# A change to a kernel

A Trainium2 kernel in raw Bass. Each change is traced through the code before it is run; then its result is given, and at the end why.

## The inputs

From the reference program:

~~~python
kernel_name = 'mk_adaln_attn_ffn_d1_seqx_r8_e28fe4'
~~~

The reference program's inputs, by name, type and shape:

~~~text
x: float32 [8, 128, 512]
itok_B_3_7: int32 [8]
itok_B_0_23: int32 [8]
L0_cond_weight: float32 [8, 512, 512]
L0_attn_wq: float32 [512, 512]
L0_attn_wk: float32 [128, 512]
L0_attn_wv: float32 [128, 512]
L0_attn_wo: float32 [512, 512]
L0_cond2_W: float32 [512, 512]
L0_cond2_b: float32 [512]
L0_cond2_lora_As: float32 [32, 512, 16]
L0_cond2_lora_Bs: float32 [32, 16, 512]
L0_ffn_gate_q: int32 [1376, 512]
L0_ffn_gate_scale: float32 [1376]
L0_ffn_gate_A: float32 [512, 32]
L0_ffn_gate_B: float32 [32, 1376]
L0_ffn_up_q: int32 [1376, 512]
L0_ffn_up_scale: float32 [1376]
L0_ffn_up_A: float32 [512, 32]
L0_ffn_up_B: float32 [32, 1376]
L0_ffn_down_q: int32 [512, 1376]
L0_ffn_down_scale: float32 [512]
L0_ffn_down_A: float32 [1376, 32]
L0_ffn_down_B: float32 [32, 512]
~~~

## The kernel

This version passes the check below. Parts that the changes do not touch are left out, as marked.

~~~python
from contextlib import ExitStack
import concourse.bass as bass
from concourse import mybir
ALU = mybir.AluOpType
ACT = mybir.ActivationFunctionType
AX_X = mybir.AxisListType.X
F32 = mybir.dt.float32
F32R = mybir.dt.float32r
BF16 = mybir.dt.bfloat16
I32 = mybir.dt.int32
P = 128
H = 512
KB = H // P
B, S = 8, 128
HALVES = 2
NB = B // HALVES
T = NB * S
NH, NKV, HD = 32, 8, 16
GROUPS = NH // NKV
PAIRS = NKV // 2
QK_SCALE = HD ** -0.5
ADAPTERS, SLOTS, R2 = 8, 32, 16
R = 32
I_TILES = 11
IP = I_TILES * P
PROJ = 6
Q_ZERO, Q_STEP, LR_SCALE, LORA_SCALE = 7.5, 0.005, 0.02, 2.0
D_CHUNKS = (I_TILES + 1) // 2
W_CHUNKS = I_TILES + D_CHUNKS
U_CHUNKS = W_CHUNKS - I_TILES % 2
PROJ_BANK = (4, 5, 6, 7, 0, 2)
ROT = 1 + GROUPS
ST_BANK = (6, 7, 3)
LATE = D_CHUNKS - 3
LEAD = 10
ON = NB - 1 + GROUPS
ST_ORDER = [0, 2, 4, 6, 1, 3, 5, 7]
MASKED = -1e30
WARM = (8, 12, 12, 3, 2, 10)
def adaln_attn_ffn(nc, xT, ids, cond_w, proj_w, wo_w, c2_w, c2_b, c2_A, c2_B, gu_q, dn_q, scales,
                   gA, uA, gB, uB, dA, dB, rope_tab, causal, eye, key_rows, head_cols, out):
    with ExitStack() as ctx:
        def sb(name, shape, dt):
            return ctx.enter_context(nc.sbuf_tensor(name, shape, dt))
        def sem(name):
            return ctx.enter_context(nc.semaphore(name))
        bank = [ctx.enter_context(nc.psum_tensor(f"bank{k}", [P, T], F32)) for k in range(8)]
        projw = sb("projw", [P, 2, KB, PROJ * P], F32R)
        wow = sb("wow", [P, 2, KB, H], F32R)
        guA = sb("guA", [P, 2, KB, 4, R], F32R)
        guB = sb("guB", [P, 2, IP], F32R)
        dnA = sb("dnA", [P, I_TILES, 4, R], F32R)
        dnB = sb("dnB", [P, H], F32R)
        headsel = sb("headsel", [NH, NKV, P], F32R)
        rope = sb("rope", [P, 2, S], F32)
        maskq = sb("maskq", [P, NB * S], BF16)
        eyef = sb("eyef", [P, P], F32)
        eyeb = sb("eyeb", [P, P], BF16)
        keyrow = sb("keyrow", [P, 4], F32)
        headcol = sb("headcol", [NH, GROUPS], F32)
        headrow = sb("headrow", [NH, NKV], F32)
        ones2 = sb("ones2", [P, 2, 32], F32)
        scale = sb("scale", [P, 2 * I_TILES + KB], F32)
        bias2 = sb("bias2", [P, KB], F32)
        ids_sb = sb("ids_sb", [1, 2 * B], I32)
        xres = sb("xres", [P, KB, T], F32)
        with nc.sbuf_tensor("qlm0", [P, GROUPS, T], F32R) as qlm0:
            pass
        stage = sb("stage", [P, 4, 1024], F32)
        wf = sb("wf", [P, 2, 1024], F32R)
        vpad = sb("vpad", [P, NB, NKV, 32], F32)
        slots = sb("slots", [P, 8, T], F32)
        nrm = sb("nrm", [P, 2, T], F32)
        khi = sb("khi", [P, 2, T], F32R)
        mx = sb("mx", [P, 2, NKV, GROUPS], F32)
        loraA = sb("loraA", [P, NB, KB, R2], F32)
        loraB = sb("loraB", [P, H], F32)
        lorah = sb("lorah", [P, T], F32)
        xc = sb("xc", [P, 2, KB, T], F32R)
        with nc.sbuf_tensor("rawp", [P, KB, PROJ * P], F32) as raw_proj:
            pass
        arena = sb("arena", [P, 3 * 4096], F32R)
        att = xc
        qhh = arena[:, 0:4096].rearrange("p (t j n) -> p t j n", t=2, j=GROUPS)
        x1 = arena[:, 0:4096].rearrange("p (a k n) -> p a k n", a=2, k=KB)
        khl = arena[:, 4096:8192].rearrange("p (g n) -> p g n", g=NKV)
        ksel = arena[:, 8192:12288].rearrange("p (g n) -> p g n", g=NKV)
        xb = arena[:, 4096:8192].rearrange("p (a k n) -> p a k n", a=2, k=KB)
        w2 = arena[:, 8192:12288].rearrange("p (a k n) -> p a k n", a=2, k=KB)
        z = arena[:, 11264:12288].rearrange("p (w n) -> p w n", w=2)
        xcf = xc[:, :, :, :].rearrange("p a k n -> p (a k n)")
        stage_flat = stage[:, :, :].rearrange("p a n -> p (a n)")
        slots_flat = slots[:, :, :].rearrange("p a n -> p (a n)")
        adapter = [stage_flat[:, 0:2048], stage_flat[:, 2048:4096], slots_flat[:, 2048:4096], slots_flat[:, 0:2048]]
        raw_w2 = stage_flat[:, 0:2048].rearrange("p (k n) -> p k n", k=KB)
        raw_wo = stage_flat[:, 2048:4096].rearrange("p (k n) -> p k n", k=KB)
        raw_B = stage_flat[:, 2048:2048 + IP]
        raw_dB = stage_flat[:, 2048 + IP:2048 + IP + H]
        raw_dA = stage_flat[:, 2048 + IP:2048 + IP + I_TILES * R].rearrange("p (n r) -> p n r", r=R)
        raw_guA = stage_flat[:, 2048:3072].rearrange("p (w k c r) -> p w k c r", w=2, k=KB, c=4)
        U_SLOT = (2, 3, 6, 7)
        R_SLOT = (2, 4, 5, 6, 7)
        kdup = (slots[:, 3, :], nrm[:, 1, :])
        qlm = (qlm0[:, :, :], wf[:, :, :].rearrange("p a n -> p (a n)").rearrange("p (j n) -> p j n", j=GROUPS))
        def hid(n, part):
            if n < 4:
                return xcf[:, 1024 * n + 512 * part:1024 * n + 512 * part + 512]
            at = (1024 * (n - 4) if n < 8 else 8192 + 1024 * (n - 8)) + 512 * part
            return arena[:, at:at + 512]
        def f(ap):
            return ap.bitcast(F32)
        def wi(m):
            return (m + 2) % 4
        wi_uses = [len([m for m in range(W_CHUNKS) if wi(m) == s]) for s in range(4)]
        def wait_convert(eng, i, m):
            s = wi(m)
            eng.wait_ge(s_wi[s], 16 * (i * wi_uses[s] + m // 4 + 1))
            if 2 <= m < I_TILES + 2:
                eng.wait_ge(s_gu, i * I_TILES + m - 1)
            elif m >= I_TILES + 2:
                eng.wait_ge(s_dn, i * D_CHUNKS + m - I_TILES - 1)
        s_wi = [sem(f"s_wi{n}") for n in range(4)]
        s_gu = sem("s_gu")
        s_dn = sem("s_dn")
        s_wc = [sem(f"s_wc{n}") for n in range(NB)]
        s_x = [sem(f"s_xin{n}") for n in range(NB)]
        s_ids = sem("s_ids")
        s_rawp = [sem(f"s_rawp{n}") for n in range(KB)]
        s_condb = sem("s_condb")
        s_w2raw = sem("s_w2raw")
        s_raw = [sem(f"s_raw{n}") for n in range(4)]
        s_c2 = sem("s_c2")
        s_zeros = sem("s_zeros")
        s_la = sem("s_la")
        s_lb = sem("s_lb")
        s_reshi = sem("s_reshi")
        s_reslo = sem("s_reslo")
        s_w2lo = sem("s_w2lo")
        s_w2hi = sem("s_w2hi")
        s_wf = sem("s_wf")
        s_wfu = sem("s_wfu")
        s_hlo = sem("s_hlo")
        s_t = sem("s_t")
        s_y = sem("s_y")
# ... lines 145 to 205 left out
        def _(sp):
            def load_adapter(i, b):
                a = sp.value_load(ids_sb[0:1, i * NB + b:i * NB + b + 1], min_val=0, max_val=ADAPTERS - 1)
                sp.dma_start(adapter[b], cond_w[bass.ds(a, 1)].rearrange("a p n -> p (a n)")).then_inc(s_wc[b], 16)
            def load_x(i):
                for b in range(NB):
                    sp.dma_start(xres[:, :, S * b:S * b + S], xT[i, :, :, S * b:S * b + S]).then_inc(s_x[b], 16)
# ... lines 213 to 215 left out
            for i in range(HALVES):
# ... lines 217 to 238 left out
                def load_w2():
                    sp.wait_ge(s_ST, (i + 1) * 8 * NB)
                    sp.dma_start(stage_flat[:, 0:2048], c2_w).then_inc(s_w2raw, 16)
# ... lines 242 to 253 left out
                for m in range(W_CHUNKS):
                    s = wi(m)
                    if m < 2:
                        sp.wait_ge(s_condb, i * (NB - 1) + 2)
                    elif m < 4:
                        sp.wait_ge(s_w2lo, i * KB + KB)
                        sp.wait_ge(s_w2hi, i * KB + KB)
                    else:
                        sp.wait_ge(s_wf, i * W_CHUNKS + m - 3)
                        sp.wait_ge(s_wfu, i * U_CHUNKS + m - 3)
                    n = 512 if m == W_CHUNKS - 1 and I_TILES % 2 else 1024
                    src = gu_q[m] if m < I_TILES else dn_q[m - I_TILES, :, 0:n]
                    sp.dma_start(stage[:, s, 0:n].bitcast(I32), src).then_inc(s_wi[s], 16)
# ... lines 267 to 284 left out
        def _(act):
# ... lines 286 to 289 left out
            def project_hi(k):
                act.wait_ge(s_rawp[k], 16)
                nc.scalar.activation(projw[:, 0, k, :], raw_proj[:, k, :], ACT.Copy).then_inc(s_projhi, 1)
            def resident_hi(r):
                act.wait_ge(s_raw[r], 16 if r == 0 else 32)
                if r == 0:
                    nc.scalar.activation(wow[:, 0, :, :], raw_wo, ACT.Copy).then_inc(s_reshi, 1)
                elif r == 1:
                    nc.scalar.activation(guB[:, 0, :], raw_B, ACT.Copy).then_inc(s_reshi, 1)
                    nc.scalar.activation(dnB[:, :], raw_dB, ACT.Copy).then_inc(s_reshi, 1)
                elif r == 2:
                    nc.scalar.activation(guB[:, 1, :], raw_B, ACT.Copy).then_inc(s_reshi, 1)
                    for c in (0, 1, 3):
# ... lines 303 to 305 left out
            for i in range(HALVES):
# ... lines 307 to 315 left out
                def k_hi(t):
                    act.wait_ge(s_kdup[t], 32 * (i + 1))
                    nc.scalar.activation(khi[64:128, t, :], kdup[t][64:128, :], ACT.Copy).then_inc(s_khi, 1)
                def k_masked(t):
                    act.wait_ge(s_klo, i * 2 + t + 1)
                    for g in range(4):
                        nc.scalar.activation(khl[:, 4 * t + g, :], kdup[t], ACT.Copy,
                                             scale=keyrow[:, g:g + 1]).then_inc(s_km, 1)
                def q_hi(j):
                    act.wait_ge(s_rope, i * GROUPS + j + 1)
                    if i == 0 and j == 0:
                        act.wait_ge(s_projlo, KB)
                    for t in range(2):
                        for r in (t, 1 - t):
                            nc.scalar.activation(qhh[64 * r:64 * r + 64, t, j, :], slots[64 * t:64 * t + 64, 4 + j, :],
                                                 ACT.Copy).then_inc(s_qhi, 1)
# ... lines 332 to 337 left out
                nc.scalar.activation(nrm[:, 0, :], bank[PROJ_BANK[-1]][:, :], ACT.Copy).then_inc(s_vT, 1)
                for j in range(1, GROUPS):
                    q_hi(j)
                def attention_hi(b):
                    act.wait_ge(s_on, i * ON + b + 1)
                    nc.scalar.activation(att[:, 0, :, S * b:S * b + S],
                                         nrm[:, b % 2, :].rearrange("p (j n) -> p j n", j=GROUPS),
                                         ACT.Copy).then_inc(s_ahi, 1)
                for b in range(NB):
# ... lines 347 to 352 left out
                    if b:
                        attention_hi(b - 1)
                    if i == 0 and b < 3:
                        resident_hi(b)
                b = NB - 1
                for j in range(GROUPS):
                    act.wait_ge(s_on, i * ON + b + j + 1)
                    nc.scalar.activation(att[:, 0, j, S * b:S * b + S], nrm[:, b % 2, S * j:S * j + S],
# ... lines 361 to 369 left out
                def convert(m):
                    if m == W_CHUNKS - 1 and I_TILES % 2:
                        return
                    wait_convert(act, i, m)
                    nc.scalar.activation(wf[:, m % 2, 512:1024], stage[:, wi(m), 512:1024].bitcast(I32), ACT.Copy,
                                         bias=-Q_ZERO).then_inc(s_wfu, 1)
# ... lines 376 to 381 left out
                def tanh(n):
                    act.wait_ge(s_g, i * I_TILES + n + 1)
                    nc.scalar.activation(slots[:, 4 + n % 2, :], slots[:, n % 2, :], ACT.Tanh,
                                         scale=0.5).then_inc(s_th, 1)
                def hidden_hi(n):
                    act.wait_ge(s_h, i * I_TILES + n + 1)
                    nc.scalar.activation(hid(n, 0), slots[:, U_SLOT[n % 4], :], ACT.Copy).then_inc(s_hhi, 1)
# ... lines 389 to 410 left out
        def _(pool):
# ... lines 412 to 419 left out
            def resident_lo(r):
                sub = nc.gpsimd.tensor_tensor
                pool.wait_ge(s_reshi, (1, 3, 7, 8)[r])
                if r == 0:
                    sub(wow[:, 1, :, :], raw_wo, f(wow[:, 0, :, :]), ALU.subtract).then_inc(s_reslo, 1)
                elif r == 1:
                    pool.wait_ge(s_alo, 1)
                    sub(guB[96:128, 0, :], raw_B[96:128], f(guB[96:128, 0, :]), ALU.subtract).then_inc(s_reslo, 1)
                    sub(dnB[96:128, :], raw_dB[96:128], f(dnB[96:128, :]), ALU.subtract).then_inc(s_reslo, 1)
                    pool.wait_ge(s_reslo, 3)
                elif r == 2:
                    pool.wait_ge(s_alo, 2)
                    sub(guB[96:128, 1, :], raw_B[96:128], f(guB[96:128, 1, :]), ALU.subtract).then_inc(s_reslo, 1)
# ... lines 433 to 436 left out
            for i in range(HALVES):
                def rotate(t):
                    x, sw = slots[:, R_SLOT[t], :], slots[:, t % 2, :]
                    pool.wait_ge(s_sw, i * ROT + t + 1)
                    sw3 = sw.rearrange("p (b n) -> p b n", b=NB)
                    sin = rope[:, 1:2, :].broadcast_to([P, NB, S])
                    nc.gpsimd.tensor_tensor(sw3, sw3, sin, ALU.mult).then_inc(s_sin, 1)
                    pool.wait_ge(s_sin, i * GROUPS + t)
                    pool.wait_ge(s_cos, i * ROT + t + 1)
                    nc.gpsimd.tensor_tensor(x, x, sw, ALU.add).then_inc(s_rope, 1)
# ... lines 447 to 456 left out
                def attention_lo(b):
                    pool.wait_ge(s_ahi, i * ON + b + 1)
                    nc.gpsimd.tensor_tensor(att[:, 1, :, S * b:S * b + S],
                                            nrm[:, b % 2, :].rearrange("p (j n) -> p j n", j=GROUPS),
                                            f(att[:, 0, :, S * b:S * b + S]), ALU.subtract).then_inc(s_alo, 1)
                for b in range(NB):
                    for n in range(NKV):
                        pool.wait_ge(s_exp, i * 32 + 8 * b + n + 1)
                        p = slots[:, n, :].rearrange("p (j q) -> p j q", j=GROUPS)
                        nc.gpsimd.affine_select(out=p, in_=p, compare_op=ALU.is_ge, fill=0.0, base=0,
                                                pattern=[[0, GROUPS], [1, S]],
                                                channel_multiplier=-1).then_inc(s_p, 1)
                    if b:
                        attention_lo(b - 1)
                    if i == 0 and b < 3:
                        resident_lo(b)
                b = NB - 1
                for j in range(GROUPS):
                    pool.wait_ge(s_ahi, i * ON + b + j + 1)
                    nc.gpsimd.tensor_tensor(att[:, 1, j, S * b:S * b + S], nrm[:, b % 2, S * j:S * j + S],
# ... lines 477 to 490 left out
                                            ALU.subtract).then_inc(s_hlo, 1)
        @block.vector
        def _(dve):
            dve.wait_ge(s_const, 16 * 7)
            nc.vector.tensor_scalar(scale[:, :], scale[:, :], Q_STEP, None, ALU.mult).then_inc(s_init, 1)
            nc.vector.tensor_copy(eyeb[:, :], eyef[:, :]).then_inc(s_init, 1)
            nc.vector.tensor_reduce(headrow[:, :], eyef[0:NH, 0:NH].rearrange("h (g j) -> h g j", j=GROUPS),
                                    AX_X, ALU.max).then_inc(s_headrow, 1)
            dve.wait_ge(s_headrow, 1)
            nc.vector.tensor_copy(headsel[:, :, :], headrow[:, :].rearrange("h (g o) -> h g o", o=1)
                                  .broadcast_to([NH, NKV, P])).then_inc(s_init, 1)
            def project_lo(k):
                dve.wait_ge(s_projhi, k + 1)
                nc.vector.tensor_tensor(projw[:, 1, k, :], raw_proj[:, k, :], f(projw[:, 0, k, :]),
                                        ALU.subtract).then_inc(s_projlo, 1)
            for i in range(HALVES):
                if i == 0:
                    project_lo(0)
                for k in range(KB):
                    dve.wait_ge(s_xchi, i * KB + k + 1)
                    nc.vector.tensor_tensor(xc[:, 1, k, :], bank[k][:, :], f(xc[:, 0, k, :]),
                                            ALU.subtract).then_inc(s_xclo, 1)
                if i == 0:
                    for k in range(1, KB):
                        project_lo(k)
                def rotate(t):
                    ps = bank[PROJ_BANK[t]]
                    dve.wait_ge(s_proj, i * PROJ + t + 1)
                    if t == 2:
                        dve.wait_ge(s_krope, i + 1)
                    if t >= 3:
                        dve.wait_ge(s_rope, i * GROUPS + t - 2)
                    nc.vector.stream_shuffle(slots[:, t % 2, :], ps[:, :],
                                             [16 * (p // 16) + (p + 8) % 16 for p in range(32)]).then_inc(s_sw, 1)
                    cos = rope[:, 0:1, :].broadcast_to([P, NB, S])
                    nc.vector.tensor_tensor(slots[:, R_SLOT[t], :].rearrange("p (b n) -> p b n", b=NB),
                                            ps[:, :].rearrange("p (b n) -> p b n", b=NB), cos,
                                            ALU.mult).then_inc(s_cos, 1)
                def rotate_k():
                    x, sw = slots[:, R_SLOT[0], :], slots[:, 0, :]
                    sw3 = sw.rearrange("p (b n) -> p b n", b=NB)
                    dve.wait_ge(s_sw, i * ROT + 1)
                    nc.vector.tensor_tensor(sw3, sw3, rope[:, 1:2, :].broadcast_to([P, NB, S]),
                                            ALU.mult).then_inc(s_ksin, 1)
                    dve.wait_ge(s_ksin, i + 1)
                    dve.wait_ge(s_cos, i * ROT + 1)
                    nc.vector.tensor_tensor(x, x, sw, ALU.add).then_inc(s_krope, 1)
                def k_lo(t):
                    dve.wait_ge(s_khi, i * 2 + t + 1)
                    nc.vector.tensor_tensor(kdup[t][64:128, :], kdup[t][64:128, :], f(khi[64:128, t, :]),
                                            ALU.subtract).then_inc(s_klo, 1)
                def q_lo(j):
                    dve.wait_ge(s_qhi, i * 16 + 4 * j + 3)
                    for t in range(2):
                        nc.vector.tensor_tensor(qlm[t][0:64, j, :], slots[64 * t:64 * t + 64, 4 + j, :],
                                                f(qhh[64 * t:64 * t + 64, t, j, :]), ALU.subtract).then_inc(s_qlo, 1)
                def maxima(s):
                    b, j, t = s // 8, s % 8 // 2, s % 2
                    dve.wait_ge(s_S, i * 32 + s + 1)
                    nc.vector.tensor_reduce(mx[:, b % 2, 4 * t:4 * t + 4, j],
                                            bank[4 + s % 2][:, :].rearrange("p (g k) -> p g k", g=4),
                                            AX_X, ALU.max).then_inc(s_max, 1)
                def store_shift(b):
                    dve.wait_ge(s_mT, i * NB + b + 1)
                    mt = bank[2][0:NH, 0:S].rearrange("h (o q) -> h o q", o=1).broadcast_to([NH, GROUPS, S])
                    sel = headcol[:, :].rearrange("h (j o) -> h j o", o=1).broadcast_to([NH, GROUPS, S])
                    for t in range(2):
                        nc.vector.tensor_tensor(qlm[t][64:64 + NH, :, S * b:S * b + S], mt, sel,
                                                ALU.mult).then_inc(s_shift, 1)
                def reciprocal(b, j):
                    if j == 0:
                        dve.wait_ge(s_pused, i * 8 + 2 * b + 2)
                        if b >= 2:
                            dve.wait_ge(s_alo, i * ON + b - 1)
                    nc.vector.reciprocal(nrm[:, b % 2, S * j:S * j + S], bank[1][:, S * j:S * j + S]).then_inc(s_rec, 1)
                def normalise(b):
                    dve.wait_ge(s_rec, i * 16 + 4 * b + 4)
                    nc.vector.tensor_tensor(nrm[:, b % 2, :], bank[0][:, :], nrm[:, b % 2, :],
                                            ALU.mult).then_inc(s_on, 1)
                rotate(0)
                rotate_k()
                rotate(1)
                rotate(2)
                k_lo(0)
                k_lo(1)
                rotate(3)
                rotate(4)
                q_lo(0)
                maxima(0)
                maxima(1)
                q_lo(1)
                maxima(2)
                maxima(3)
                q_lo(2)
                maxima(4)
                maxima(5)
                maxima(6)
                maxima(7)
                q_lo(3)
                store_shift(0)
                dve.wait_ge(s_vtr, i + 1)
                vt = bank[3][:, :].rearrange("p (b m c d) -> p b m c d", b=NB, m=PAIRS, c=2)
                vp = vpad[:, :, :, :].rearrange("p b (m c) n -> p b m c n", c=2)
                for c in range(2):
                    nc.vector.tensor_copy(vp[:, :, :, c, 16 * c:16 * c + 16], vt[:, :, :, c, :]).then_inc(s_v, 1)
                for s in range(8, 32):
                    b, n = s // 8, (s - LEAD) % 8
                    maxima(s)
                    if (s - LEAD) // 8 >= 1 and s >= LEAD:
                        if n < 4:
                            reciprocal((s - LEAD) // 8 - 1, n)
                        elif n == 4:
                            normalise((s - LEAD) // 8 - 1)
                    if s >= 16 and (s - LEAD) % 8 == 7:
                        store_shift((s - LEAD + 1) // 8)
                store_shift(NB - 1)
                for j in range(GROUPS):
                    reciprocal(NB - 2, j)
                normalise(NB - 2)
                b = NB - 1
                for j in range(GROUPS):
                    reciprocal(b, j)
                    dve.wait_ge(s_rec, i * 16 + 4 * b + j + 1)
                    nc.vector.tensor_tensor(nrm[:, b % 2, S * j:S * j + S], bank[0][:, S * j:S * j + S],
                                            nrm[:, b % 2, S * j:S * j + S], ALU.mult).then_inc(s_on, 1)
                for k in range(KB):
                    dve.wait_ge(s_wo, i * KB + k + 1)
                    nc.vector.tensor_tensor(xres[:, k, :], bank[4 + k][:, :], xres[:, k, :],
                                            ALU.add).then_inc(s_x1, 1)
                for b in range(NB):
                    dve.wait_ge(s_lh, i * NB + b + 1)
                    nc.vector.tensor_scalar(lorah[32 * b:32 * b + R2, S * b:S * b + S],
                                            bank[4][32 * b:32 * b + R2, 0:S], LORA_SCALE, None,
                                            ALU.mult).then_inc(s_lhs, 1)
                for k in range(KB):
                    dve.wait_ge(s_xbhi, i * KB + k + 1)
                    nc.vector.scalar_tensor_tensor(out=xb[:, 1, k, :], in0=bank[k][:, :], scalar=bias2[:, k:k + 1],
                                                   in1=f(xb[:, 0, k, :]), op0=ALU.add,
                                                   op1=ALU.subtract).then_inc(s_xblo, 1)
                def low_rank(k, w, ps):
                    dve.wait_ge(s_zp, i * 3 + k + 1)
                    nc.vector.tensor_copy(z[:, w, :], ps[:, :]).then_inc(s_zhi, 1)
                    dve.wait_ge(s_zhi, i * 3 + k + 1)
                    nc.vector.tensor_tensor(z[R:2 * R, w, :], ps[R:2 * R, :], f(z[R:2 * R, w, :]),
                                            ALU.subtract).then_inc(s_z, 1)
                def convert(m):
                    wait_convert(dve, i, m)
                    nc.vector.tensor_scalar(wf[:, m % 2, 0:512], stage[:, wi(m), 0:512].bitcast(I32), -Q_ZERO, None,
                                            ALU.add).then_inc(s_wf, 1)
                def hidden(n):
                    g, u, th = slots[:, n % 2, :], slots[:, U_SLOT[n % 4], :], slots[:, 4 + n % 2, :]
                    dve.wait_ge(s_th, i * I_TILES + n + 1)
                    nc.vector.scalar_tensor_tensor(out=th, in0=th, scalar=1.0, in1=g, op0=ALU.add,
                                                   op1=ALU.mult).then_inc(s_h1, 1)
                    dve.wait_ge(s_h1, i * I_TILES + n + 1)
                    dve.wait_ge(s_u, i * I_TILES + n + 1)
                    nc.vector.scalar_tensor_tensor(out=u, in0=th, scalar=0.5, in1=u, op0=ALU.mult,
                                                   op1=ALU.mult).then_inc(s_h, 1)
                convert(0)
                convert(1)
                low_rank(0, 0, bank[5])
                low_rank(1, 1, bank[6])
                for n in range(I_TILES):
                    gl, ul = bank[4 * (n % 2) + 2], bank[4 * (n % 2) + 3]
                    g, u = slots[:, n % 2, :], slots[:, U_SLOT[n % 4], :]
                    convert(n + 2)
                    dve.wait_ge(s_tgu, i * 2 * I_TILES + 2 * n + 1)
                    nc.vector.scalar_tensor_tensor(out=g, in0=gl[:, :], scalar=LR_SCALE, in1=g, op0=ALU.mult,
                                                   op1=ALU.add).then_inc(s_g, 1)
                    dve.wait_ge(s_tgu, i * 2 * I_TILES + 2 * n + 2)
                    nc.vector.scalar_tensor_tensor(out=u, in0=ul[:, :], scalar=LR_SCALE, in1=u, op0=ALU.mult,
                                                   op1=ALU.add).then_inc(s_u, 1)
                    if n:
                        hidden(n - 1)
                hidden(I_TILES - 1)
                for m in range(I_TILES + 2, LATE + I_TILES + 1):
                    convert(m)
                low_rank(2, 0, bank[0])
                for m in range(LATE + I_TILES + 1, W_CHUNKS):
                    convert(m)
                for k in range(KB):
                    dve.wait_ge(s_dl, i * KB + k + 1)
                    nc.vector.scalar_tensor_tensor(out=slots[:, k, :], in0=bank[k][:, :], scalar=LR_SCALE,
                                                   in1=xres[:, k, :], op0=ALU.mult, op1=ALU.add).then_inc(s_t, 1)
                for k in range(KB):
                    dve.wait_ge(s_t, i * KB + k + 1)
                    dve.wait_ge(s_dno, i * KB + k + 1)
                    nc.vector.scalar_tensor_tensor(out=slots[:, k, :], in0=bank[4 + k][:, :],
                                                   scalar=scale[:, 2 * I_TILES + k:2 * I_TILES + k + 1],
                                                   in1=slots[:, k, :], op0=ALU.mult, op1=ALU.add).then_inc(s_y, 1)
        @block.tensor
        def _(pe):
            mm = nc.tensor.matmul
            def split3(ps, whi, wlo, xhi, xlo, start, stop):
                mm(ps, whi, xhi, start=start, stop=False)
                mm(ps, whi, xlo, start=False, stop=False)
                return mm(ps, wlo, xhi, start=False, stop=stop)
            def keep_warm(n, k):
                for _ in range(n):
                    mm(bank[k][:, :], eyeb[:, :], maskq[:, :], start=True, stop=True)
            pe.wait_ge(s_init, 3)
            keep_warm(WARM[0], 0)
            for i in range(HALVES):
                if i:
                    pe.wait_ge(s_t, i * KB)
                    keep_warm(WARM[1], 0)
                for b in range(NB):
                    pe.wait_ge(s_x[b], i * 16 + 16)
                    pe.wait_ge(s_wc[b], i * 16 + 16)
                    w = adapter[b].rearrange("p (k n) -> p k n", k=KB)
                    for o in range(KB):
                        for k in range(KB):
                            last = mm(bank[o][:, S * b:S * b + S], w[:, k, P * o:P * o + P],
                                      xres[:, k, S * b:S * b + S], start=(k == 0), stop=(k == KB - 1))
                        if b == NB - 1:
                            last.then_inc(s_cond, 1)
                    if b < NB - 1:
                        last.then_inc(s_condb, 1)
                def project(t, k):
                    last = split3(bank[PROJ_BANK[t]][:, :], projw[:, 0, k, P * t:P * t + P],
                                  projw[:, 1, k, P * t:P * t + P], xc[:, 0, k, :], xc[:, 1, k, :],
                                  k == 0, k == KB - 1)
                    if k == KB - 1:
                        last.then_inc(s_proj, 1)
                if i:
                    pe.wait_ge(s_y, i * KB)
                for k in range(KB):
                    pe.wait_ge(s_xclo, i * KB + k + 1)
                    if i == 0:
                        pe.wait_ge(s_projlo, k + 1)
                    for t in range(2):
                        project(t, k)
                def scores(s):
                    b, j, t = s // 8, s % 8 // 2, s % 2
                    ps = bank[4 + s % 2]
                    if b == 0:
                        pe.wait_ge(s_km, i * 8 + 4 * t + 4)
                        pe.wait_ge(s_qhi, i * 16 + 4 * j + 2 * t + 2)
                    if s >= 2:
                        pe.wait_ge(s_max, i * 32 + s - 1)
                    else:
                        pe.wait_ge(s_cos, i * ROT + 2)
                    mm(ps[:, :], eyeb[:, :], maskq[:, :], start=True, stop=False)
                    mm(ps[:, :], qhh[:, t, j, S * b:S * b + S], khl[:, 4 * t:4 * t + 4, S * b:S * b + S],
                       start=False, stop=True).then_inc(s_S, 1)
                def turn_max(b):
                    pe.wait_ge(s_max, i * 32 + 8 * b + 8)
                    if b:
                        pe.wait_ge(s_shift, 2 * (i * NB + b))
                    nc.tensor.transpose(bank[2][0:NH, 0:S], mx[:, b % 2, :, :].rearrange("p g j -> p (g j)"),
                                        eyef[:, :]).then_inc(s_mT, 1)
                def scores_turned(s):
                    b, g = s // 8, ST_ORDER[s % 8]
                    ps = bank[ST_BANK[s % 3]]
                    if b == 0:
                        pe.wait_ge(s_ksel[g // 4], i * 16 + 16)
                        pe.wait_ge(s_sel, (i + 1) * 16 * NB)
                        pe.wait_ge(s_qlo, i * 8 + 8)
                    if s == 2:
                        pe.wait_ge(s_v, i * 2 + 2)
                    if s % 8 == 0:
                        pe.wait_ge(s_shift, 2 * (i * NB + b + 1))
                    if s >= 3:
                        pe.wait_ge(s_exp, i * 32 + s - 2)
                    tokens = slice(S * b, S * b + S)
                    mm(ps[:, :], khl[:, g, tokens], qhh[:, g // 4, :, tokens], start=True, stop=False)
                    mm(ps[:, :], ksel[0:64 + NH, g, tokens], qlm[g // 4][0:64 + NH, :, tokens],
                       start=False, stop=True).then_inc(s_ST, 1)
                def values(b, c):
                    if c == 0 and b:
                        pe.wait_ge(s_on, i * ON + b)
                    pe.wait_ge(s_p, i * 32 + 8 * b + 4 * c + 4)
                    for m in range(PAIRS):
                        mm(bank[0][32 * m:32 * m + 32, :], vpad[:, b, 2 * m + c, :], slots[:, 4 * c + m, :],
                           start=(c == 0), stop=(c == 1), tile_position=(0, 32 * m))
                    for m in range(PAIRS):
                        last = mm(bank[1][32 * m:32 * m + 32, :], ones2[:, c, :], slots[:, 4 * c + m, :],
                                  start=(c == 0), stop=(c == 1), tile_position=(0, 32 * m))
                    last.then_inc(s_pused, 1)
                for t in range(2, PROJ):
                    for k in range(KB):
                        project(t, k)
                keep_warm(WARM[2], 1)
                for s in range(6):
                    scores(s)
                    if s % 2:
                        keep_warm(WARM[3], 1)
                pe.wait_ge(s_zeros, 6)
                pe.wait_ge(s_vT, i + 1)
                for b in range(NB):
                    last = nc.tensor.transpose(bank[3][:, S * b:S * b + S], nrm[:, 0, S * b:S * b + S], eyef[:, :])
                last.then_inc(s_vtr, 1)
                scores(6)
                scores(7)
                keep_warm(WARM[4], 1)
                turn_max(0)
                for s in range(8, LEAD):
                    scores(s)
                for s in range(8 * NB):
                    scores_turned(s)
                    if s + LEAD < 8 * NB:
                        scores(s + LEAD)
                    if s % 8 == 7:
                        b = s // 8
                        values(b, 0)
                        if b + 1 < NB:
                            turn_max(b + 1)
                        values(b, 1)
                keep_warm(WARM[5], 3)
                if i == 0:
                    pe.wait_ge(s_reslo, 1)
                for j in range(GROUPS):
                    pe.wait_ge(s_alo, i * ON + NB + j)
                    for o in range(KB):
                        last = split3(bank[4 + o][:, :], wow[:, 0, j, P * o:P * o + P], wow[:, 1, j, P * o:P * o + P],
                                      att[:, 0, j, :], att[:, 1, j, :], j == 0, j == GROUPS - 1)
                        if j == GROUPS - 1:
                            last.then_inc(s_wo, 1)
                for k in range(KB):
                    pe.wait_ge(s_w2lo, i * KB + k + 1)
                    pe.wait_ge(s_x1lo, i * KB + k + 1)
                    if k == KB - 1:
                        pe.wait_ge(s_la, (i + 1) * 16 * NB)
                        for b in range(NB):
                            for kk in range(KB):
                                last = mm(bank[4][32 * b:32 * b + R2, 0:S], loraA[:, b, kk, :],
                                          xres[:, kk, S * b:S * b + S], start=(kk == 0), stop=(kk == KB - 1),
                                          tile_position=(0, 32 * b))
                            last.then_inc(s_lh, 1)
                    for o in range(KB):
                        split3(bank[o][:, :], w2[:, 0, k, P * o:P * o + P], w2[:, 1, k, P * o:P * o + P],
                               x1[:, 0, k, :], x1[:, 1, k, :], k == 0, False)
                pe.wait_ge(s_lb, (i + 1) * 16 * NB)
                pe.wait_ge(s_lhs, i * NB + NB)
                for o in range(KB):
                    mm(bank[o][:, :], loraB[:, P * o:P * o + P], lorah[:, :], start=False,
                       stop=True).then_inc(s_c2, 1)
                if i == 0:
                    pe.wait_ge(s_reslo, 6)
                for k in range(KB):
                    pe.wait_ge(s_xblo, i * KB + k + 1)
                    for w in range(2):
                        wt = guA[:, w, k, :, :].rearrange("p c r -> p (c r)")
                        mm(bank[5 + w][:, :], wt, xb[:, 0, k, :], start=(k == 0), stop=False)
                        last = mm(bank[5 + w][:, :], wt, xb[:, 1, k, :], start=False, stop=(k == KB - 1))
                        if k == KB - 1:
                            last.then_inc(s_zp, 1)
                for n in range(I_TILES):
                    ps = [bank[4 * (n % 2) + c] for c in range(4)]
                    if n >= 2:
                        pe.wait_ge(s_u, i * I_TILES + n - 1)
                    pe.wait_ge(s_wf, i * W_CHUNKS + n + 1)
                    pe.wait_ge(s_wfu, i * U_CHUNKS + n + 1)
                    wt = wf[:, n % 2, :].rearrange("p (w k o) -> p w k o", w=2, k=KB)
                    for w in range(2):
                        for k in range(KB):
                            mm(ps[w][:, :], wt[:, w, k, :], xb[:, 0, k, :], start=(k == 0), stop=False)
                            mm(ps[w][:, :], wt[:, w, k, :], xb[:, 1, k, :], start=False, stop=(k == KB - 1))
                    if n == 0:
                        pe.wait_ge(s_z, i * 3 + 2)
                    for w in range(2):
                        last = mm(ps[2 + w][:, :], guB[:, w, P * n:P * n + P], z[:, w, :], start=True, stop=True)
                    last.then_inc(s_gu, 1)
                pe.wait_ge(s_u, i * I_TILES + I_TILES - 1)
                for c in range(D_CHUNKS):
                    m = I_TILES + c
                    if c == LATE:
                        pe.wait_ge(s_hlo, (i + 1) * I_TILES)
                        for n in range(I_TILES):
                            wt = dnA[:, n, :, :].rearrange("p c r -> p (c r)")
                            mm(bank[0][:, :], wt, hid(n, 0), start=(n == 0), stop=False)
                            last = mm(bank[0][:, :], wt, hid(n, 1), start=False, stop=(n == I_TILES - 1))
                        last.then_inc(s_zp, 1)
                    if c == LATE + 1:
                        pe.wait_ge(s_z, i * 3 + 3)
                        for o in range(KB):
                            mm(bank[o][:, :], dnB[:, P * o:P * o + P], z[:, 0, :], start=True,
                               stop=True).then_inc(s_dl, 1)
                    pe.wait_ge(s_wf, i * W_CHUNKS + m + 1)
                    pe.wait_ge(s_wfu, i * U_CHUNKS + min(m + 1, U_CHUNKS))
                    for n in range(2 * c, min(2 * c + 2, I_TILES)):
                        pe.wait_ge(s_hlo, i * I_TILES + n + 1)
                        for o in range(KB):
                            wt = wf[:, m % 2, 512 * (n % 2) + P * o:512 * (n % 2) + P * o + P]
                            mm(bank[4 + o][:, :], wt, hid(n, 0), start=(n == 0), stop=False)
                            last = mm(bank[4 + o][:, :], wt, hid(n, 1), start=False, stop=(n == I_TILES - 1))
                            if n == I_TILES - 1:
                                last.then_inc(s_dno, 1)
                    if c < D_CHUNKS - 1:
                        last.then_inc(s_dn, 1)
def kernel(**inputs):
    import numpy as np
    import ml_dtypes
    import concourse.bacc as bacc
    from concourse.bass_utils import run_bass_kernel_spmd
    a = {k: np.asarray(v) for k, v in inputs.items()}
    def blocks(w):
        return w.reshape(-1, P, w.shape[1]).transpose(1, 0, 2).reshape(P, -1)
    def pad(w, axis):
        n = IP - w.shape[axis]
        return np.pad(w, [(0, n if d == axis else 0) for d in range(w.ndim)])
    arrays = {}
    arrays["xT"] = a["x"].reshape(HALVES, T, KB, P).transpose(0, 3, 2, 1)
    arrays["ids"] = np.concatenate([a["itok_B_3_7"], a["itok_B_0_23"]]).reshape(1, 2 * B)
    arrays["cond_w"] = a["L0_cond_weight"].transpose(0, 2, 1).reshape(ADAPTERS, KB, P, H).transpose(
        0, 2, 1, 3).reshape(ADAPTERS, P, KB * H)
    wq = a["L0_attn_wq"].reshape(NKV, GROUPS, HD, H)
    rows = [a["L0_attn_wk"]]
    rows += [wq[:, j].reshape(P, H) for j in range(GROUPS)] + [a["L0_attn_wv"]]
    arrays["proj_w"] = blocks(np.concatenate(rows).T)
    wo = a["L0_attn_wo"].T.reshape(NKV, GROUPS, HD, H).transpose(1, 0, 2, 3).reshape(H, H)
    arrays["wo_w"] = blocks(wo)
    arrays["c2_w"] = blocks(a["L0_cond2_W"].T)
# ... lines 904 to 914 left out
    arrays["gA"] = blocks(np.tile(a["L0_ffn_gate_A"], (1, 4)))
    arrays["uA"] = blocks(np.tile(a["L0_ffn_up_A"], (1, 4)))
    arrays["gB"] = np.tile(pad(a["L0_ffn_gate_B"], 1), (4, 1))
    arrays["uB"] = np.tile(pad(a["L0_ffn_up_B"], 1), (4, 1))
    arrays["dA"] = blocks(pad(a["L0_ffn_down_A"], 0))
    arrays["dB"] = np.tile(a["L0_ffn_down_B"], (4, 1))
# ... lines 921 to 923 left out
    arrays["rope_tab"] = np.tile(np.stack([np.cos(angle), np.sin(angle) * sign], 1), (P // HD, 1, 1)).astype(np.float32)
    q, k = np.arange(S)[:, None], np.arange(S)[None, :]
    arrays["causal"] = np.tile(np.where(k <= q, 0.0, MASKED), (1, NB)).astype(ml_dtypes.bfloat16)
    arrays["eye"] = np.eye(P, dtype=np.float32)
    arrays["key_rows"] = (np.arange(P)[:, None] % 64 // HD == np.arange(4)).astype(np.float32)
    arrays["head_cols"] = -(np.arange(NH)[:, None] % GROUPS == np.arange(GROUPS)).astype(np.float32)
    nc = bacc.Bacc("TRN2", target_bir_lowering=False, num_devices=1)
    aps, ins = {}, {}
    for name, v in arrays.items():
        v = np.ascontiguousarray(v)
        ins[f"in_{name}_dram"] = v
        aps[name] = nc.dram_tensor(f"in_{name}_dram", v.shape, mybir.dt.from_np(v.dtype), kind="ExternalInput").ap()
    out = nc.dram_tensor("out_0_dram", (HALVES, P, KB, T), F32, kind="ExternalOutput").ap()
# ... lines 937 to 941 left out
~~~

## The check

Each version is built for the chip and then run in the instruction-level simulator with its race detector on. The run must end, and the outputs must be finite and agree with the reference within bounds. A version can fail by a data race, a semaphore race, a deadlock, NaN or inf, wrong values, a read of memory that it has not written, or a refusal by the build. The simulator fills memory that was never written with NaN and refuses most reads of bytes that still belong to an earlier tile. The race detector takes semaphore waits and drains, with what follows from them, as order. Queue order serves between TensorE's matmuls and transposes, except in the row-tile case below; on another engine it does not order a compute instruction's write after an earlier compute instruction's read, whatever the distance. It also counts as data races, when nothing orders them, two engines on one PSUM bank and 32-partition quadrant, reads included; two matmuls from different row tiles of one tiling mode into one bank and quadrant; and two Pool instructions in which different Q7 cores both read or both write the same 16 partitions, the cores being counted from each operand's start partition. A wait on an engine's compute instruction covers its earlier compute instructions. Most reads of SBUF or PSUM bytes last written under another tensor's name are refused, padding included.

## Change 1, to the kernel above

~~~diff
--- before.py
+++ after.py
@@ -36,6 +36,7 @@
 ON = NB - 1 + GROUPS
 ST_ORDER = [0, 2, 4, 6, 1, 3, 5, 7]
 MASKED = -1e30
+VALUES_AT = (0, 2)
 WARM = (8, 12, 12, 3, 2, 10)
 def adaln_attn_ffn(nc, xT, ids, cond_w, proj_w, wo_w, c2_w, c2_b, c2_A, c2_B, gu_q, dn_q, scales,
                    gA, uA, gB, uB, dA, dB, rope_tab, causal, eye, key_rows, head_cols, out):
@@ -593,19 +594,22 @@
                 vp = vpad[:, :, :, :].rearrange("p b (m c) n -> p b m c n", c=2)
                 for c in range(2):
                     nc.vector.tensor_copy(vp[:, :, :, c, 16 * c:16 * c + 16], vt[:, :, :, c, :]).then_inc(s_v, 1)
-                for s in range(8, 32):
-                    b, n = s // 8, (s - LEAD) % 8
+                for s in range(8, 8 * NB):
                     maxima(s)
-                    if (s - LEAD) // 8 >= 1 and s >= LEAD:
-                        if n < 4:
-                            reciprocal((s - LEAD) // 8 - 1, n)
-                        elif n == 4:
-                            normalise((s - LEAD) // 8 - 1)
-                    if s >= 16 and (s - LEAD) % 8 == 7:
-                        store_shift((s - LEAD + 1) // 8)
+                    b, n = s // 8, s % 8
+                    if n == 0 and b > 1:
+                        store_shift(b - 1)
+                    b, n = divmod(s - 8 - LEAD - VALUES_AT[1], 8)
+                    if b >= 0:
+                        if n < GROUPS:
+                            reciprocal(b, n)
+                        elif n == GROUPS:
+                            normalise(b)
                 store_shift(NB - 1)
+                done = divmod(8 * NB - 1 - 8 - LEAD - VALUES_AT[1], 8)
                 for j in range(GROUPS):
-                    reciprocal(NB - 2, j)
+                    if (NB - 2, j) > done:
+                        reciprocal(NB - 2, j)
                 normalise(NB - 2)
                 b = NB - 1
                 for j in range(GROUPS):
@@ -787,15 +791,17 @@
                 for s in range(8, LEAD):
                     scores(s)
                 for s in range(8 * NB):
+                    b, n = s // 8, s % 8
                     scores_turned(s)
                     if s + LEAD < 8 * NB:
                         scores(s + LEAD)
-                    if s % 8 == 7:
-                        b = s // 8
-                        values(b, 0)
-                        if b + 1 < NB:
-                            turn_max(b + 1)
-                        values(b, 1)
+                    if n == 16 - LEAD and b + 1 < NB:
+                        turn_max(b + 1)
+                    for c in range(2):
+                        if b and n == VALUES_AT[c]:
+                            values(b - 1, c)
+                for c in range(2):
+                    values(NB - 1, c)
                 keep_warm(WARM[5], 3)
                 if i == 0:
                     pe.wait_ge(s_reslo, 1)
~~~

### Trace

1. The diff, hunk by hunk.
   - New constant `VALUES_AT = (0, 2)`.
   - DVE loop, `s` from 8 to 31: `store_shift(b - 1)` now follows `maxima(8b)` for b > 1. `reciprocal` and `normalise` are placed by `divmod(s - 8 - LEAD - VALUES_AT[1], 8)`. This touches `mx`, `qlm`, `nrm`, banks 0, 1, 2, 4, 5 and `s_max`, `s_shift`, `s_rec`, `s_on`.
   - DVE tail: `done` filters the `reciprocal(NB - 2, j)` calls, and `normalise(NB - 2)` stays.
   - PE loop: `turn_max(b + 1)` moves to n == 6. `values(b - 1, c)` moves to n == 0 and n == 2 of the next block, and the last block's values come after the loop. This touches banks 0, 1, 2, `slots`, `s_mT`, `s_pused`.

2. PE schedule with numbers. `LEAD` is 10, so trip s issues `scores_turned(s)` and then `scores(s+10)` while s < 22. `turn_max(1)`, `(2)`, `(3)` come at s = 6, 14, 22. `values(0,0)` comes at s = 8, `values(0,1)` at 10, `values(1,0)` at 16, `values(1,1)` at 18, `values(2,0)` at 24, `values(2,1)` at 26, and block 3 after the loop.

3. Does moving `turn_max` block anything? `turn_max(1)` waits `s_max >= 16`, which `maxima(15)` meets. `scores(15)` went out at s = 5. `maxima(8)` to `maxima(15)` have no other new work between them on DVE. Its wait `s_shift >= 2` comes from `store_shift(0)`. `store_shift(1)` follows `maxima(16)`, whose `scores(16)` precedes `turn_max(1)` in trip 6. `scores_turned(8)` then finds `s_shift >= 4`. This part proceeds.

4. `mx` reuse: `maxima(16)` overwrites half 0, which `turn_max(0)` read. It waits for `scores(16)`, a later PE instruction than `turn_max(0)`, so that read is covered. `maxima(24)` overwrites half 1 after `scores(24)` at s = 14, later than `turn_max(1)` at s = 6. Bank 2 is rewritten only after `pe.wait_ge(s_shift, 2 * (i * NB + b))`. The buffers are ordered.

5. The new distance to the probabilities: can exponential 8 overwrite slot 0 before `values(0,0)` reads it? `values(0,0)` is now issued after `scores_turned(8)`, so a wait on that score alone would no longer cover the read. The ACT loop's waits are in lines 347 to 352, which are left out. PE increments `s_pused` once for each c, while DVE's printed waits need only every second count. That is compatible with a finer wait in the hidden ACT lines but does not establish it. This point stays open and cannot carry the verdict.

6. Would such a finer wait hang? Exponential 8 needs count 1, from `values(0,0)` at s = 8. The first PE wait that includes exponential 8 is `s_exp >= 9` in `scores_turned(11)`. Both block-0 values have been issued by s = 10, so no cycle arises even if ACT waited for count 2.

7. DVE `reciprocal`/`normalise` schedule. The offset is 8 + 10 + 2 = 20.
   - s = 20 gives (0,0), so `reciprocal(0,0)`; s = 23 gives (0,3).
   - s = 24 gives (0,4), so `normalise(0)`.
   - s = 25 to 27 give nothing.
   - s = 28 gives (1,0), and s = 31 gives (1,3), so `reciprocal(1,3)`.
   
   `normalise(1)` needs (1,4), which is s = 32. `range(8, 8 * NB)` ends at 31.

8. Does the tail supply it? `done = divmod(11, 8)` is (1,3). For j = 0 to 3, (2,j) > (1,3) is true, so all four `reciprocal(2,j)` are issued. `normalise(NB - 2)` is `normalise(2)`. No line issues `normalise(1)`. In the earlier code, s = 30 gave (s-10) = 20, block 1, n = 4, so the call was present there.

9. Consequence for `s_on` in half 0. `reciprocal(0,0)` waits `s_pused >= 2`, met by `values(0,1)` at s = 10, and that itself follows `scores(20)`. `maxima(24)`, `store_shift(2)` and `normalise(0)` run, raising `s_on` to 1. `values(1,0)` at s = 16 needs `s_on >= 1` and proceeds. `scores(24)` had already been issued at s = 14, so DVE can reach that point. `values(1,1)` raises `s_pused` to 4, which serves `reciprocal(1,0)` at DVE s = 28. `maxima(31)` has its score at PE s = 21, `turn_max(3)` follows at s = 22, and `store_shift(3)` can run.

10. DVE now reaches `reciprocal(2, 0)`, whose line is `dve.wait_ge(s_pused, i * 8 + 2 * b + 2)`, so it needs 6. PE reaches s = 24 and `values(2,0)`, whose line is `if c == 0 and b: pe.wait_ge(s_on, i * ON + b)`, so it needs 2. `s_on` is 1. The next increment of `s_on` in DVE order is `normalise(2)`, behind the blocked reciprocal. `s_pused` reaches 5 only when `values(2,0)` issues, and 6 only at `values(2,1)`. Each queue waits on the other.

11. Is there another producer? The printed `s_on` increments are in `normalise` and in the block 3 loop, both on DVE and both behind the block. ACT's `attention_hi(1)` also waits for `s_on >= 2`, so it cannot help. The `s_alo` wait in `reciprocal(2,0)` needs 1, which the b = 0 chain can provide after `normalise(0)`; it is not the cause.

12. Banks 0 and 1: `values(1,0)` starts after `normalise(0)` has read bank 0 and after the reciprocals that precede it on the same engine. The move opens no conflict there before the stop.

13. Weighing: the missing `normalise(1)` makes a two-queue cycle in the first half, on every schedule. Numerical damage cannot be reached, because the run cannot finish. The remaining rival is a data race on `slots` if the hidden exponential code lacks a `s_pused` wait. It would come earlier but rests on unseen lines. The forecast is a deadlock between PE at `values(2,0)` and DVE at `reciprocal(2,0)`.

Verdict before the run: it deadlocks (chance of passing: 2 in 100).

### Result

The version deadlocked.

~~~text
DeadlockException: Deadlock detected!
simulate(): machine quiescent with 11 timeline(s) still parked — deadlock:
  Core 0: DVE waits for PE, PE waits for DVE.
  Core 0: DVE is stuck at I-1565 (EventSemaphore, just before kernel.py:566): s_pused (Sem160) is 4 and must be >= 6. PE I-2616 (Matmult, kernel.py:771) would add 1, but comes 8 instructions after I-2608, where PE is stuck; 11 more instructions would add to it.
  Core 0: PE is stuck at I-2608 (EventSemaphore, just before kernel.py:768): s_on (Sem157) is 1 and must be >= 2. DVE I-1571 (TensorTensor, kernel.py:569) would add 1, but comes 5 instructions after I-1565, where DVE is stuck; 10 more instructions would add to it.
  Core 0: PL is stuck at I-1192 (TensorTensor, kernel.py:460): s_ahi (Sem158) is 1 and must be >= 2. ACT I-587 (Activation, kernel.py:344) would add 1, but ACT is stuck at it; 12 more instructions would add to it.
  Core 0: SP is stuck at I-195 (EventSemaphore, just before kernel.py:250): s_reshi (Sem129) is 3 and must be >= 7. ACT I-589 (Activation, 
~~~

## Trying a fix

Steps 7, 8 and 10 already found it: DVE parks at `reciprocal(2, 0)` with `s_pused` 4 of 6, and PE parks at `values(2, 0)` with `s_on` 1 of 2, because the tail never issues `normalise(1)`. The tail must supply every call after `done`.

~~~diff
--- before.py
+++ after.py
@@ -608,8 +608,11 @@
                 store_shift(NB - 1)
                 done = divmod(8 * NB - 1 - 8 - LEAD - VALUES_AT[1], 8)
-                for j in range(GROUPS):
-                    if (NB - 2, j) > done:
-                        reciprocal(NB - 2, j)
-                normalise(NB - 2)
+                for b in range(NB - 1):
+                    for n in range(GROUPS + 1):
+                        if (b, n) > done:
+                            if n < GROUPS:
+                                reciprocal(b, n)
+                            else:
+                                normalise(b)
                 b = NB - 1
                 for j in range(GROUPS):
~~~

With `done` at (1, 3), the tail issues `normalise(1)`, four `reciprocal(2, j)` and `normalise(2)`. `s_on` reaches 2 before DVE asks for `s_pused` 6, so `values(2, 0)` and `values(2, 1)` proceed; block 3 then finds `s_on` 3, and each half again adds seven. The remaining risk is the left-out exponential code: it likely waits on `s_pused`, but without that the moved values would race on `slots`. Chance of passing: 87 in 100.

The patched version passed the check.

The run confirms that the tail now carries every pending call: the version passed, though it was not run on a chip. The patch cures the fault and adds no wait beyond the one on `s_rec` that the restored `normalise(1)` carries. It gives up nothing of the change, and PE's new order stands. A lone `normalise(1)` ahead of the tail's reciprocals would also do for these constants. The forecast's remark on the exponential's `s_pused` wait is a guess at left-out lines.

## Why change 1 failed

A wait whose count is short is met only by an increment that can still arrive; here the only further ones for `s_on` and `s_pused` stand behind the two parked waits. Before the change the loop itself issued `normalise(1)`, at `s = 30`, so a tail that began with block 2 was complete. A chip would hang as well, since the Trainium skill's page on debugging hangs names unsatisfiable semaphore waits as a cause.

The trace in hindsight. The forecast of the trace was right. Step 8 decided it, by comparing `done` with the calls that the tail issues, and step 10 turned the gap into a deadlock. Step 5 rested on left-out ACT lines, namely whether an exponential waits for the values that read its slot. The patched version keeps the same PE order and raises no race, so for the simulator that doubt is closed; the hidden line itself stays unseen.

To carry over. When a software-pipelined loop's offset or bounds change, list every (block, step) pair that falls past the loop's end and check that the tail issues each one, once, including the last step of an earlier block. Then match each missing increment against the other engine's next wait.
